# A change to a kernel

A Trainium2 kernel in raw Bass. Each change is traced through the code before it is run; then its result is given, and at the end why.

## The inputs

From the reference program:

~~~python
kernel_name = 'mk_decoder_preln_d1_seqx_r8_404d3a'
~~~

The reference program's inputs, by name, type and shape:

~~~text
x: float32 [4, 256, 256]
ctx_2048: float32 [4, 256, 256]
L0_attn_w_qkv: float32 [768, 256]
L0_attn_w_o: float32 [256, 256]
L0_ffn_w1: float32 [1024, 256]
L0_ffn_b1: float32 [1024]
L0_ffn_w2: float32 [256, 1024]
L0_ffn_b2: float32 [256]
~~~

## The kernel

This version passes the check below. Parts that the changes do not touch are left out, as marked.

~~~python
from contextlib import ExitStack
import concourse.bass as bass
from concourse import mybir
ALU = mybir.AluOpType
ACT = mybir.ActivationFunctionType
AX = mybir.AxisListType
F32 = mybir.dt.float32
F32R = mybir.dt.float32r
BF16 = mybir.dt.bfloat16
P = 128
MAXROW = 96
NEG = -1.0e30
ROUND = 12582912.0
EPS_LN = 1e-5
EPS_RMS = 1e-6
EPS_Q = 1e-5
S_RING = 2
# ... lines 18 to 20 left out
        self.u, self.kind, self.b, self.c, self.heads, self.first = u, kind, b, c, heads, first
        self.end = first + heads
def plan(B):
    units, first = [], 0
    for kind, heads in (("self", 8), ("cross", 4)):
        for b in range(B):
            for c in range(2):
                units.append(Unit(len(units), kind, b, c, heads, first))
                first += heads
    n1 = 2 * B
    dense = {u: [] for u in range(-1, len(units) + 3)}
    for b in range(1, B):
        dense[2 * b - 2].append(("qkv", b))
# ... lines 34 to 50 stand in the diff
    H2 = 8
    HD2 = S // H2
    INNER = w1.shape[0]
    C = S // P
    J = INNER // P
    SCALE1 = float(HD) ** -0.5
    SCALE2 = float(HD2) ** -0.5
    HC = H // 2
    R1, R2 = HD, HD2
    assert C == 2 and D == 2 * P and 3 * R2 == MAXROW and 3 * R1 <= MAXROW
    units, dense, stack_slot = plan(B)
    NU = len(units)
    gen_of, n = {}, 0
    def count(piece):
        nonlocal n
        for i in range(GEN_USES[piece[0]]):
            gen_of[piece + (i,)] = n
            n += 1
# ... lines 69 to 74 stand in the diff
        for piece in dense[u]:
            count(piece)
    with ExitStack() as stack:
        def sb(name, shape, dt=F32):
            return stack.enter_context(nc.sbuf_tensor(name, shape, dt))
        def sem(name):
            return stack.enter_context(nc.semaphore(name))
        ps_s = stack.enter_context(nc.psum_tensor("ps_s", [P, S_RING, 512], F32))
        ps_t = stack.enter_context(nc.psum_tensor("ps_t", [P, T_RING, 512], F32))
        ps_v = stack.enter_context(nc.psum_tensor("ps_v", [P, 512], F32))
        ps_g = stack.enter_context(nc.psum_tensor("ps_g", [P, 2, 512], F32))
# ... lines 86 to 94 stand in the diff
        wo_raw = sb("wo_raw", [P, 2, D])
        wqkv_t = sb("wqkv_t", [P, 2, 3 * D])
        wo_t = sb("wo_t", [P, 2, D])
        w_raw = sb("w_raw", [P, INNER * D // P])
        w_sign = sb("w_sign", [P, INNER * D // P], BF16)
        w1_t = sb("w1_t", [P, 2, INNER], BF16)
        w2_t = sb("w2_t", [P, J, D], BF16)
        w_abs = sb("w_abs", [P, 2])
        w_mean = sb("w_mean", [P, 2])
        b1_all = sb("b1_all", [P, INNER])
        b2_all = sb("b2_all", [P, D])
        stats = sb("stats", [P, 3, B, C, 6])
        mv = sb("mv", [P, 3, B, C, 2])
        var_e = sb("var_e", [P, 3, B, C])
        rstd = sb("rstd", [P, 3, B, C])
# ... lines 110 to 114 left out
        k_hi = sb("k_hi", [P, C, S], F32R)
        k_lo = sb("k_lo", [P, C, S], F32R)
        v_pad = sb("v_pad", [P, 2, C, H, 32])
        q_st = sb("q_st", [P, 2, HC, C, S], F32R)
        k_st = sb("k_st", [P, 2, HC, C, S], F32R)
# ... lines 120 to 126 stand in the diff
        y2_lo = sb("y2_lo", [P, C, D], F32R)
        ctx_raw = sb("ctx_raw", [P, 2, C, D])
        ctx_t = sb("ctx_t", [P, B, 2, S])
        ctx_st = sb("ctx_st", [MAXROW, H2, D])
        def cross(st, b):
            return st[:, b // 2].rearrange("p (b h) c t -> p b (h c) t", b=2)[:, b % 2]
        def cross_free(eng, b):
            eng.wait_ge(s["t_full"], units[2 * (B - 2 + b // 2) + 1].end)
        y3_q = sb("y3_q", [P, C, D], BF16)
        y3_t = sb("y3_t", [P, 2, S], BF16)
        sc = sb("sc", [P, B, 16, C])
        hid = v_pad[:].rearrange("p a c h e -> p a (c h e)")
        junk = sb("junk", [P, INNER], BF16)
        h_q = w_sign[:].rearrange("p (c i) -> p c i", c=C)
        h_m = w_raw[:, 0:INNER]
        y3 = w_raw[:, INNER:INNER + C * D].rearrange("p (c f) -> p c f", c=C)
# ... lines 143 to 157 stand in the diff
            s[name] = [sem(f"{name}{b}") for b in range(B)]
        x_in = [s[f"x_in{b}"] for b in range(B)]
        row_in = [s["row_in0"], s["row_in1"]]
        gen_full = [s["gen_full0"], s["gen_full1"]]
        gen_free = [s["gen_free0"], s["gen_free1"]]
        def gen(piece, i=0):
            k = gen_of[piece + (i,)]
            return k, ps_g[:, k % 2, :]
        def wait_gen_free(eng, k):
            if k >= 2:
                eng.wait_ge(gen_free[k % 2], k // 2)
        def wait_gen_done(eng, piece, i=0):
            k = gen_of[piece + (i,)]
            eng.wait_ge(gen_free[k % 2], k // 2 + 1)
        def wait_gen_full(eng, k):
            eng.wait_ge(gen_full[k % 2], k // 2 + 1)
# ... lines 174 to 187 left out
        l_seq = {(0, b): b + 1 for b in range(B)}
# ... lines 189 to 194 left out
        def _(sp):
            def load_ctx(b):
                if b >= 2:
                    wait_gen_done(sp, ("ctx_t", b - 2))
                sp.dma_start(ctx_raw[:, b % 2], ctx[b].rearrange("(c p) n -> p c n", p=P)).then_inc(s["ctx_in"][b], 16)
                if b >= 1:
                    sp.wait_ge(s["k2_ready"], b)
                for g in range(3):
# ... lines 203 to 208 stand in the diff
                                                       ((k_hi, k_lo, k_hi), k_st, "k_stacked"))):
                    wait_gen_done(sp, ("qkv", b), 1 + i)
                    for g, part in enumerate(parts):
                        sp.dma_start(
                            st[R1 * g:R1 * (g + 1), b % 2].bitcast(F32), part[:].bitcast(F32)
                        ).then_inc(s[done][b], 16)
            def y2_store(b):
                sp.wait_ge(s["y2_hi_ready"], b + 1)
                sp.dma_start(scratch[b, 0].rearrange("(c p) f -> p c f", p=P),
                             y2_hi[:].bitcast(F32)).then_inc(s["y2_out"][b], 16)
                sp.wait_ge(s["y2_lo_ready"], b + 1)
# ... lines 220 to 227 left out
            def max_rows(un):
                wait_gen_done(sp, ("max", un.u))
                if un.kind == "self":
                    dst = q_st[MAXROW:MAXROW + 1, un.b % 2, :, un.c, :]
                else:
                    dst = cross(q_st, un.b)[MAXROW:MAXROW + 1, 4 * un.c:4 * un.c + 4, :]
                sp.dma_start(dst.bitcast(F32), neg[0:un.heads, un.u % 2].bitcast(F32)).then_inc(row_in[un.u % 2], 16)
            sp.dma_start(xs[:, 0], x[0].rearrange("(c p) f -> p c f", p=P)).then_inc(x_in[0], 16)
            sp.dma_start(wq_raw[:], w_qkv.rearrange("(o p) f -> p o f", p=P)).then_inc(s["wqkv_in"], 16)
            for b in range(1, B):
                sp.dma_start(xs[:, b], x[b].rearrange("(c p) f -> p c f", p=P)).then_inc(x_in[b], 16)
# ... lines 239 to 245 stand in the diff
            sp.dma_start(b2_all[:], bass.AP(tensor=b2.tensor, offset=b2.offset, ap=[[0, P], [1, D]])).then_inc(s["bias_in"], 16)
            for u in range(-1, NU + 3):
                for b in stack_slot.get(u, ()):
                    y2_stack(b)
                if u + 1 < NU:
                    max_rows(units[u + 1])
# ... lines 252 to 258 stand in the diff
                    if piece == "w1_t":
                        sp.wait_ge(s["sign_done"], 1)
                        sp.dma_start(w_raw[:].rearrange("p (o f) -> p o f", o=C),
                                     w2.rearrange("(o p) f -> p o f", p=P)).then_inc(s["w2_in"], 16)
                    if piece == "ffn_down":
                        for c in range(C):
                            wait_gen_done(sp, ("ffn_down", b), C + c)
                            sp.dma_start(out[b, c * P:(c + 1) * P, :], xs[:, b, c, :]).then_inc(s["out_stored"], 16)
            sp.wait_ge(s["out_stored"], 16 * B * C)
        @block.gpsimd
        def _(pool):
            steps = [0]
            def link(ins):
                steps[0] += 1
# ... lines 273 to 311 stand in the diff
                        pool.tensor_tensor(y2_lo[:], y2[:], y2_hi[:].bitcast(F32), ALU.subtract).then_inc(s["y2_lo_ready"], 1)
# ... lines 313 to 327 stand in the diff
            def link(ins):
                steps[0] += 1
                ins.then_inc(s["act_step"], 1)
                act.wait_ge(s["act_step"], steps[0])
            def weights(w, w_in, col, t_dst):
# ... lines 333 to 335 left out
                for i in range(2):
                    k, tile = gen((w, 0), i)
                    wait_gen_full(act, k)
                    act.activation(t_dst(i), tile.bitcast(BF16).rearrange("p (j o) -> p j o", j=J),
                                   ACT.Copy).then_inc(gen_free[k % 2], 1)
            def qkv(b):
                k, tile = gen(("qkv", b), 0)
                wait_gen_full(act, k)
                act.activation(x_t[:], tile.rearrange("p (f t) -> p f t", f=2), ACT.Copy).then_inc(gen_free[k % 2], 1)
                for i, (hi, stacked, ready) in enumerate(((q_hi, "q_stacked", "q_hi_ready"), (k_hi, "k_stacked", "k_hi_ready"))):
                    k, tile = gen(("qkv", b), 1 + i)
                    wait_gen_full(act, k)
                    if b >= 1:
                        act.wait_ge(s[stacked][b - 1], 48)
                    act.activation(hi[:], tile.rearrange("p (c t) -> p c t", c=C), ACT.Copy).then_inc(s[ready], 1)
                k, tile = gen(("qkv", b), 3)
                wait_gen_full(act, k)
# ... lines 353 to 359 stand in the diff
                act.activation(dst[:, :, :, 1, HD:2 * HD], src[:, :, :, 1, :], ACT.Copy).then_inc(gen_free[k % 2], 1)
            def exps(un):
                if un.u >= 2:
                    act.wait_ge(s["pv_full"], un.u - 1)
                for i in range(un.heads):
                    t = un.first + i
                    act.wait_ge(s["t_full"], t + 1)
# ... lines 367 to 376 stand in the diff
                                   accum_out=sc[:, b, 10, c:c + 1]).then_inc(s["sq_done"], 1)
                    act.wait_ge(s["sq_done"], C * b + c + 1)
            def piece_of(piece, b):
                if piece == "qkv":
                    qkv(b)
                if piece == "wo_t":
                    k, tile = gen((piece, 0))
                    wait_gen_full(act, k)
                    act.activation(wo_t[:], tile.rearrange("p (e o) -> p e o", e=2), ACT.Copy).then_inc(gen_free[k % 2], 1)
                if piece == "w1_t":
                    weights("w1_t", "w1_in", 0, lambda i: w1_t[:, i, :].rearrange("p (j o) -> p j o", j=J))
                if piece == "w2_t":
                    weights("w2_t", "w2_in", 1, lambda i: w2_t[:, :, i * P:(i + 1) * P])
                    k, tile = gen((piece, 0), 2)
                    wait_gen_full(act, k)
                    act.activation(w_mean[:], tile[:, 0:2], ACT.Copy, scale=1.0 / (INNER * D)).then_inc(gen_free[k % 2], 1)
                if piece == "ctx_t":
# ... lines 394 to 407 stand in the diff
                        act.activation(h_t[:, c], tile.bitcast(BF16).rearrange("p (j t) -> p j t", j=J),
                                       ACT.Copy).then_inc(gen_free[k % 2], 1)
            for i in range(3):
                k, tile = gen(("wqkv_t", 0), i)
                wait_gen_full(act, k)
                src = tile.rearrange("p (f o) -> p f o", f=2)
                dst = wqkv_t[:, :, i * D:(i + 1) * D]
                if i < 2:
                    for f in range(2):
                        last = act.activation(dst[:, f].rearrange("p (c d h) -> p c h d", c=C, d=HD),
                                              src[:, f].rearrange("p (c h d) -> p c h d", c=C, d=HD), ACT.Copy)
                else:
                    last = act.activation(dst, src, ACT.Copy)
# ... lines 421 to 426 stand in the diff
                    piece_of(piece, b)
        @block.vector
        def _(dve):
            steps = [0]
            def link(ins):
# ... lines 432 to 441 stand in the diff
                dve.tensor_scalar(var_e[:, l, b, :], mv[:, l, b, :, 1], EPS_LN, None, ALU.add).then_inc(s["var_ready"], 1)
            def normalise(l, b, dst):
                dve.wait_ge(s["rstd_ready"], l_seq[(l, b)])
                for c in range(C):
                    last = dve.tensor_scalar(dst[:, c, :], xs[:, b, c, :], mv[:, l, b, c, 0:1],
                                             rstd[:, l, b, c:c + 1], ALU.subtract, ALU.mult)
                return last
            def norm1(b):
                if b >= 1:
                    wait_gen_done(dve, ("qkv", b - 1))
                normalise(0, b, y1).then_inc(s["y1_ready"], 1)
            def qkv(b):
                for i, (hi, lo, stacked, ready) in enumerate((
                        (q_hi, q_lo, "q_stacked", "q_hi_ready"),
                        (k_hi, k_lo, "k_stacked", "k_hi_ready"))):
                    k, tile = gen(("qkv", b), 1 + i)
                    wait_gen_full(dve, k)
                    dve.wait_ge(s[ready], b + 1)
                    if b >= 1:
                        dve.wait_ge(s[stacked][b - 1], 48)
                    dve.tensor_tensor(lo[:], tile.rearrange("p (c t) -> p c t", c=C), hi[:].bitcast(F32),
# ... lines 463 to 480 stand in the diff
                if un.u >= 2:
# ... lines 482 to 503 stand in the diff
                if b >= 1:
                    dve.wait_ge(s["y2_out"][b - 1], 32)
                dve.tensor_copy(y2_hi[:], y2[:]).then_inc(s["y2_hi_ready"], 1)
            def hi_context(b):
# ... lines 508 to 587 stand in the diff
                        ffn_norm(b)
                    if piece == "ffn_up":
# ... lines 590 to 597 stand in the diff
                k, tile = gen(piece, i)
                wait_gen_free(pe, k)
                if idn is identb:
                    tile = tile.bitcast(BF16)
                at = 0
                for src, rows in blocks:
                    last = pe.transpose(tile[0:rows, at:at + P], src, idn[:])
                    at += P
                last.then_inc(gen_full[k % 2], 1)
            def products(piece, i, groups):
                k, tile = gen(piece, i)
                wait_gen_free(pe, k)
                for a, e, terms in groups:
                    for j, (lhs, rhs) in enumerate(terms):
                        last = pe.matmul(tile[:, a:e], lhs, rhs, start=(j == 0), stop=(j == len(terms) - 1))
                last.then_inc(gen_full[k % 2], 1)
            def qkv(b):
                pe.wait_ge(s["y1_ready"], b + 1)
                turns(("qkv", b), 0, [(y1[:, c, f * P:(f + 1) * P], P) for f in range(2) for c in range(C)])
                wait_gen_done(pe, ("qkv", b))
# ... lines 618 to 624 left out
            def scores(un, i):
                h = un.first + i
                q, k = stack_tiles(un)[i]
                if h >= S_RING:
# ... lines 629 to 639 stand in the diff
                q, k = stack_tiles(un)[i]
                if t >= T_RING:
                    pe.wait_ge(s["exp_done"], t - T_RING + 1)
# ... lines 643 to 657 stand in the diff
                        for r in range(2):
                            for n in range(2):
                                for g in range(4):
# ... lines 661 to 665 left out
                                    last = pe.matmul(ps_v[32 * g:32 * g + 32, a:o + 256], lhs, rhs,
                                                     start=(r == 0 and n == 0), stop=(r == 1 and n == 1))
                    else:
                        for n in range(2):
                            for g in range(4):
                                at = (4 * un.c + g) * 32
                                lhs = ones[:, 0:32] if den else ctx_t[:, un.b, n, at:at + 32]
                                last = pe.matmul(ps_v[32 * g:32 * g + 32, o:o + 256], lhs,
                                                 prob(un, g)[:, n * 256:(n + 1) * 256], start=(n == 0), stop=(n == 1))
                last.then_inc(s["pv_full"], 1)
            def piece_of(piece, b):
# ... lines 677 to 686 left out
                if piece == "w2_t":
                    pe.wait_ge(s["sign_done"], 2)
                    w = w_sign[:].rearrange("p (c j q) -> p c j q", c=C, j=J)
                    for c in range(C):
                        turns((piece, 0), c, [(w[:, c, j, :], P) for j in range(J)], identb)
                    products((piece, 0), 2, [(0, 2, [(ones[:], w_abs[:])])])
                if piece == "ctx_t":
                    pe.wait_ge(s["ctx_in"][b], 16)
# ... lines 695 to 713 stand in the diff
                        pe.wait_ge(s["hq_ready"], C * b + c + 1)
                        turns((piece, b), c, [(h_q[:, c, j * P:(j + 1) * P], P) for j in range(J)], identb)
                    wait_gen_done(pe, ("w2_t", 0), 1)
# ... lines 717 to 719 left out
            pe.wait_ge(s["const_ready"], 1)
# ... lines 721 to 723 left out
            wait_gen_done(pe, ("wqkv_t", 0), 2)
            qkv(0)
            for u in range(-1, NU + 3):
                un = units[u] if 0 <= u < NU else None
                nx = units[u + 1] if u + 1 < NU else None
                if nx and nx.kind == "self" and nx.c == 0:
                    pe.wait_ge(s["q_stacked"][nx.b], 48)
                    pe.wait_ge(s["k_stacked"][nx.b], 48)
                if nx and nx.kind == "cross" and nx.c == 0:
                    pe.wait_ge(s["q2_in"][nx.b], 48)
                    pe.wait_ge(s["k2_ready"], nx.b + 1)
                if un:
                    pe.wait_ge(row_in[u % 2], 16 * (u // 2 + 1))
                for i in range(8):
                    if un and i < un.heads:
# ... lines 739 to 744 stand in the diff
                    turns(("max", nx.u), 0, [(mx[:, nx.u % 2, m * step:(m + 1) * step], step) for m in range(2)])
                for piece, b in dense[u]:
                    piece_of(piece, b)
# ... lines 748 to 750 left out
def kernel(**inputs):
# ... lines 752 to 756 left out
    for name in _INS:
        a = np.ascontiguousarray(inputs[name])
        arrays[f"in_{name}"] = a
        args.append(nc.dram_tensor(f"in_{name}", a.shape, mybir.dt.from_np(a.dtype), kind="ExternalInput").ap())
# ... lines 761 to 766 left out
~~~

## The check

Each version is built for the chip and then run in the instruction-level simulator with its race detector on. The run must end, and the outputs must be finite and agree with the reference within bounds. A version can fail by a data race, a semaphore race, a deadlock, NaN or inf, wrong values, a read of memory that it has not written, or a refusal by the build. The simulator fills memory that was never written with NaN and refuses most reads of bytes that still belong to an earlier tile.

## Change 1, to the kernel above

~~~diff
--- before.py
+++ after.py
@@ -34,17 +34,19 @@
     dense[-1].append(("wo_t", 0))
     for b in range(B):
         dense[2 * b + 3].append(("proj", b))
+        dense[2 * b + 4].append(("norm2", b))
         dense[n1 - 2 + b].append(("ctx_t", b))
-        dense[n1 + 2 * b + 2].append(("ffn_norm", b))
-        dense[n1 + 2 * b + 3].append(("ffn_up", b))
-        dense[n1 + 2 * b + 4].append(("ffn_down", b))
+    for b in range(B):
+        last = n1 + 2 * b + 1
+        dense[last + 1].append(("ffn_norm", b))
+        dense[last + 2].append(("ffn_up", b))
+        dense[last + 3].append(("ffn_down", b))
     dense[1].append(("w1_t", 0))
     dense[3].append(("w2_t", 0))
-    stack_slot = {n1 - 2 + b: [b] for b in range(B - 1)}
-    stack_slot[n1 + 2] = [B - 1]
+    stack_slot = {n1 - 2: [0], n1 - 1: [1], n1 + 1: [2], n1 + 3: [3]}
     return units, dense, stack_slot
-GEN_USES = {"wqkv_t": 3, "wo_t": 1, "ctx_t": 1, "w1_t": 2, "w2_t": 3, "qkv": 4, "proj": 1,
-            "ffn_norm": 1, "ffn_up": 4, "ffn_down": 4}
+GEN_USES = {"wqkv_t": 3, "wo_t": 1, "ctx_t": 1, "w1_t": 2, "w2_t": 3, "qkv": 4, "proj": 1, "norm2": 0,
+            "ffn_norm": 0, "ffn_up": 5, "ffn_down": 4}
 def decoder(nc, x, ctx, w_qkv, w_o, w1, b1, w2, b2, out, scratch):
     B, S, D = x.shape
     H, HD = 16, D // 16
@@ -69,6 +71,10 @@
     count(("wqkv_t", 0))
     count(("qkv", 0))
     for u in range(-1, NU + 3):
+        if 0 < u <= NU:
+            for i in range(2):
+                gen_of[("den", u - 1, i)] = n
+                n += 1
         if u + 1 < NU:
             gen_of[("max", u + 1, 0)] = n
             n += 1
@@ -86,9 +92,9 @@
         xs = sb("xs", [P, B, C, D])
         ident = sb("ident", [P, P])
         identb = sb("identb", [P, P], BF16)
-        mask_s = sb("mask_s", [P, P], BF16)
-        mask_t = sb("mask_t", [P, P], BF16)
-        half = sb("half", [P, 2])
+        identr = sb("identr", [P, P], F32R)
+        mask = sb("mask", [P, C, P], F32R)
+        expo = sb("expo", [P, 2, 2])
         ones = sb("ones", [P, P])
         pair_ones = sb("pair_ones", [P, 2, 32])
         wq_raw = sb("wq_raw", [P, 6, D])
@@ -120,7 +126,9 @@
         mx = sb("mx", [P, 2, 16])
         neg = sb("neg", [HC, 2, S], F32R)
         probs = sb("probs", [P, 2, HC * 384])
-        rec = sb("rec", [P, S])
+        summed = sb("summed", [P, 2, 512])
+        rec = sb("rec", [P, C, 8])
+        rec_rows = sb("rec_rows", [P, C, P])
         ret = sb("ret", [P, S])
         attn_t = sb("attn_t", [P, 2, C, S])
         y2_hi = sb("y2_hi", [P, C, D], F32R)
@@ -143,15 +151,15 @@
         y3_m = w_raw[:, INNER + C * D:INNER + 2 * C * D].rearrange("p (c f) -> p c f", c=C)
         h_t = sb("h_t", [P, C, J, P], BF16)
         names = """x2b_ready x_in0 x_in1 x_in2 x_in3 wqkv_in wo_in w1_in w2_in bias_in
-            const_ready const_step pads_ready
+            const_ready const_step pads0_ready pads1_ready v_pad_ready mask_done sum_ready rec_ready
             gen_full0 gen_full1 gen_free0 gen_free1
-            s_full s_free t_full exp_done pv_full pv_free
+            s_full s_free t_full exp_done pv_full attended
               sign_done
             y1_ready  q_hi_ready  k_hi_ready  v_ready
              row_in0 row_in1
             var_ready rstd_ready y2_hi_ready y2_lo_ready k2_hi_ready k2_ready
-             scale1_in scale1_out  y3q_ready   gelu_done sq_done
-            scale2_in scale2_out hq_ready   out_stored
+             peak1_ready scale1_out  y3q_ready   gelu_done sq_done
+            peak2_ready scale2_out round2_done hq_ready   out_stored
             dve_step act_step pool_step""".split()
         s = {name: sem(name) for name in names}
         for name in ("q_stacked", "k_stacked", "ctx_in", "ctx_st_in", "y2_out", "q2_in"):
@@ -203,6 +211,8 @@
                     sp.dma_start(ctx_st[R2 * g:R2 * (g + 1)],
                                  ctx[b].rearrange("(h d) n -> d h n", d=R2)).then_inc(s["ctx_st_in"][b], 16)
             def restack(b):
+                if b == 1:
+                    sp.wait_ge(s["pads1_ready"], 2)
                 if b >= 2:
                     sp.wait_ge(s["t_full"], units[2 * (b - 2) + 1].end)
                 for i, (parts, st, done) in enumerate((((q_hi, q_hi, q_lo), q_st, "q_stacked"),
@@ -239,7 +249,7 @@
             sp.dma_start(wo_raw[:], w_o.rearrange("(o p) f -> p o f", p=P)).then_inc(s["wo_in"], 16)
             sp.dma_start(w_raw[:].rearrange("p (o f) -> p o f", o=J),
                          w1.rearrange("(o p) f -> p o f", p=P)).then_inc(s["w1_in"], 16)
-            sp.wait_ge(s["pads_ready"], 2)
+            sp.wait_ge(s["pads0_ready"], 2)
             restack(0)
             load_ctx(0)
             sp.dma_start(b1_all[:], bass.AP(tensor=b1.tensor, offset=b1.offset, ap=[[0, P], [1, INNER]])).then_inc(s["bias_in"], 16)
@@ -252,7 +262,7 @@
                 for piece, b in dense[u]:
                     if piece == "qkv":
                         restack(b)
-                    if piece == "proj":
+                    if piece == "norm2":
                         y2_store(b)
                     if piece == "ctx_t" and b + 1 < B:
                         load_ctx(b + 1)
@@ -273,39 +283,70 @@
                 ins.then_inc(s["pool_step"], 1)
                 pool.wait_ge(s["pool_step"], steps[0])
             pool.memset(ident[:], 0.0).then_inc(s["const_step"], 1)
-            pool.memset(half[:], -0.5)
-            pool.memset(mask_s[:], 0.0).then_inc(s["const_step"], 1)
-            pool.memset(mask_t[:], 0.0).then_inc(s["const_step"], 1)
+            pool.memset(expo[:, 0, :], -0.5)
+            pool.memset(expo[:, 1, :], -1.0)
             pool.memset(ones[:], 1.0)
             pool.memset(pair_ones[:], 0.0).then_inc(s["const_step"], 1)
-            pool.wait_ge(s["const_step"], 4)
+            pool.memset(ret[:, 0:P], 0.0).then_inc(s["const_step"], 1)
+            pool.wait_ge(s["const_step"], 3)
             link(pool.affine_select(out=ident[:], in_=ident[:], compare_op=ALU.not_equal, fill=1.0, base=0,
-                               pattern=[[-1, P]], channel_multiplier=1))
+                                    pattern=[[-1, P]], channel_multiplier=1))
             pool.tensor_copy(identb[:], ident[:])
-            pool.affine_select(out=mask_s[:], in_=mask_s[:], compare_op=ALU.is_ge, fill=NEG, base=0,
-                               pattern=[[-1, P]], channel_multiplier=1)
-            pool.affine_select(out=mask_t[:], in_=mask_t[:], compare_op=ALU.is_ge, fill=NEG, base=0,
-                               pattern=[[1, P]], channel_multiplier=-1)
+            pool.tensor_copy(identr[:], ident[:])
+            for c in range(C):
+                pool.affine_select(out=mask[:, c, :], in_=ret[:, 0:P], compare_op=ALU.is_ge, fill=NEG, base=0,
+                                   pattern=[[-1, P]], channel_multiplier=1)
             pool.memset(pair_ones[:, 0, 0:16], 1.0)
             pool.memset(pair_ones[:, 1, 16:32], 1.0).then_inc(s["const_ready"], 1)
+            link(pool.memset(k_st[:, 0].bitcast(F32), 0.0))
+            link(pool.memset(k_st[MAXROW:MAXROW + 1, 0].bitcast(F32), 1.0))
+            pool.sem_inc(s["pads0_ready"], 1)
             splits = [0]
             def lo_context(b):
                 pool.wait_ge(s["k2_hi_ready"], b + 1)
                 k2 = cross(k_st, b)[R2:2 * R2]
                 pool.wait_ge(s["y2_lo_ready"], splits[0])
+                pool.wait_ge(s["mask_done"], masks[0])
+                pool.wait_ge(s["rstd_ready"], roots[0])
                 pool.tensor_tensor(k2, ctx_st[R2:2 * R2], k2.bitcast(F32), ALU.subtract).then_inc(s["k2_ready"], 1)
                 pool.wait_ge(s["k2_ready"], b + 1)
+            masks, roots = [0], [0]
+            def causal(un):
+                for i in range(0, un.heads, 2):
+                    pool.wait_ge(s["exp_done"], un.first + i + 2)
+                    p = probs[:, un.u % 2, i * 384:(i + 2) * 384].rearrange("p (h w) -> p h w", h=2)[:, :, 0:2 * P]
+                    p = p.rearrange("p h (c m) -> p h c m", c=C)
+                    pool.affine_select(out=p, in_=p, compare_op=ALU.is_ge, fill=0.0, base=0,
+                                       pattern=[[0, 2], [0, C], [1, P]], channel_multiplier=-1).then_inc(s["mask_done"], 1)
+                    masks[0] += 1
             def inverse_root(l, b):
                 pool.wait_ge(s["var_ready"], l_seq[(l, b)])
-                pool.tensor_tensor(rstd[:, l, b, :], var_e[:, l, b, :], half[:], ALU.pow).then_inc(s["rstd_ready"], 1)
+                pool.tensor_tensor(rstd[:, l, b, :], var_e[:, l, b, :], expo[:, 0, :], ALU.pow).then_inc(s["rstd_ready"], 1)
+                roots[0] = l_seq[(l, b)]
+            def quant_scale(b, peak, rms, root_dim, w, g, a):
+                v = sc[:, b]
+                link(pool.tensor_tensor(v[:, 3, :], v[:, peak, :], v[:, rms, :], ALU.mult))
+                link(pool.tensor_scalar(v[:, 4, :], v[:, 3, :], 1.0 / root_dim, EPS_Q, ALU.mult, ALU.max))
+                link(pool.tensor_tensor(v[:, 5, :], v[:, 4, :], expo[:, 1, :], ALU.pow))
+                link(pool.tensor_scalar(v[:, a, :], v[:, 4, :], w_mean[:, w:w + 1], 1.0 / 127.0, ALU.mult, ALU.mult))
+                link(pool.tensor_tensor(v[:, 3, :], v[:, 5, :], v[:, rms, :], ALU.mult))
+                return pool.tensor_scalar(v[:, g, :], v[:, 3, :], 127.0 / root_dim, None, ALU.mult)
             for b in range(B):
                 inverse_root(0, b)
+                if b == 0:
+                    link(pool.memset(k_st[:, 1].bitcast(F32), 0.0))
+                    link(pool.memset(k_st[MAXROW:MAXROW + 1, 1].bitcast(F32), 1.0))
+                    pool.sem_inc(s["pads1_ready"], 1)
             for u in range(-1, NU + 3):
+                if 0 <= u < NU and units[u].kind == "self":
+                    causal(units[u])
                 for piece, b in dense[u]:
+                    v = sc[:, b]
                     if piece == "ctx_t":
                         lo_context(b)
                     if piece == "proj":
                         inverse_root(1, b)
+                    if piece == "norm2":
                         pool.wait_ge(s["y2_hi_ready"], b + 1)
                         if b >= 1:
                             pool.wait_ge(s["y2_out"][b - 1], 32)
@@ -313,15 +354,24 @@
                         splits[0] = b + 1
                     if piece == "ffn_norm":
                         inverse_root(2, b)
-                        pool.wait_ge(s["scale1_in"], b + 1)
-                        pool.tensor_tensor(sc[:, b, 1, :], sc[:, b, 0, :], half[:], ALU.pow).then_inc(s["scale1_out"], 1)
-                        pool.wait_ge(s["bias_in"], 32)
+                        pool.wait_ge(s["rstd_ready"], l_seq[(2, b)])
+                        link(pool.tensor_tensor(v[:, 3, :], mv[:, 2, b, :, 1], rstd[:, 2, b, :], ALU.mult))
+                        link(pool.tensor_tensor(v[:, 4, :], v[:, 3, :], rstd[:, 2, b, :], ALU.mult))
+                        link(pool.tensor_scalar(v[:, 0, :], v[:, 4, :], EPS_RMS, None, ALU.add))
+                        link(pool.tensor_tensor(v[:, 1, :], v[:, 0, :], expo[:, 0, :], ALU.pow))
+                        if b == 0:
+                            wait_gen_done(pool, ("w2_t", 0), 2)
+                            pool.wait_ge(s["bias_in"], 32)
+                        pool.wait_ge(s["peak1_ready"], b + 1)
+                        quant_scale(b, 2, 1, D ** 0.5, 0, 6, 9).then_inc(s["scale1_out"], 1)
                         for c in range(C):
                             pool.tensor_tensor(xs[:, b, c, :], xs[:, b, c, :], b2_all[:], ALU.add).then_inc(s["x2b_ready"], 1)
                     if piece == "ffn_up":
-                        for c in range(C):
-                            pool.wait_ge(s["scale2_in"], C * b + c + 1)
-                            pool.tensor_tensor(sc[:, b, 8, c:c + 1], sc[:, b, 7, c:c + 1], half[:, 0:1], ALU.pow).then_inc(s["scale2_out"], 1)
+                        pool.wait_ge(s["sq_done"], C * (b + 1))
+                        link(pool.tensor_scalar(v[:, 7, :], v[:, 10, :], 1.0 / INNER, EPS_RMS, ALU.mult, ALU.add))
+                        link(pool.tensor_tensor(v[:, 8, :], v[:, 7, :], expo[:, 0, :], ALU.pow))
+                        pool.wait_ge(s["peak2_ready"], C * (b + 1))
+                        quant_scale(b, 11, 8, INNER ** 0.5, 1, 12, 13).then_inc(s["scale2_out"], 1)
         @block.scalar
         def _(act):
             steps = [0]
@@ -353,7 +403,7 @@
                 if b >= 2:
                     act.wait_ge(s["pv_full"], 2 * b - 2)
                 if b == 0:
-                    act.wait_ge(s["pads_ready"], 2)
+                    act.wait_ge(s["v_pad_ready"], 1)
                 dst = v_pad[:, b % 2].rearrange("p t (g r) e -> p t g r e", r=2)
                 src = tile.rearrange("p (t g r d) -> p t g r d", t=C, r=2, d=HD)
                 act.activation(dst[:, :, :, 0, 0:HD], src[:, :, :, 0, :], ACT.Copy)
@@ -367,10 +417,15 @@
                     src = ps_t[:, t % T_RING, P:512] if un.kind == "self" else ps_t[:, t % T_RING, :]
                     act.activation(prob(un, i), src, ACT.Exp,
                                    scale=SCALE1 if un.kind == "self" else SCALE2).then_inc(s["exp_done"], 1)
+            def sums(un):
+                act.wait_ge(s["pv_full"], un.u + 1)
+                if un.u >= 2:
+                    act.wait_ge(s["attended"], un.u - 1)
+                act.activation(summed[:, un.u % 2], ps_v[:], ACT.Copy).then_inc(s["sum_ready"], 1)
             def ffn_up(b):
                 for c in range(C):
                     for i in range(2):
-                        wait_gen_done(act, ("ffn_up", b), 2 * c + i)
+                        wait_gen_done(act, ("ffn_up", b), 1 + 2 * c + i)
                     act.activation(hid[:, c, :], hid[:, c, :], ACT.Gelu).then_inc(s["gelu_done"], 1)
                     act.wait_ge(s["gelu_done"], C * b + c + 1)
                     act.activation(junk[:], hid[:, c, :], ACT.Square,
@@ -394,14 +449,17 @@
                     k, tile = gen((piece, b))
                     wait_gen_full(act, k)
                     act.activation(ctx_t[:, b], tile.rearrange("p (k t) -> p k t", k=2), ACT.Copy).then_inc(gen_free[k % 2], 1)
-                if piece == "ffn_norm":
+                if piece == "ffn_up":
                     k, tile = gen((piece, b))
                     wait_gen_full(act, k)
                     act.activation(y3_t[:], tile[:, 0:256].bitcast(BF16).rearrange("p (f t) -> p f t", f=2),
                                    ACT.Copy).then_inc(gen_free[k % 2], 1)
-                if piece == "ffn_up":
                     ffn_up(b)
                 if piece == "ffn_down":
+                    act.wait_ge(s["scale2_out"], b + 1)
+                    for c in range(C):
+                        act.activation(hid[:, c, :], hid[:, c, :], ACT.Copy, scale=sc[:, b, 12, c:c + 1],
+                                       bias=ROUND).then_inc(s["round2_done"], 1)
                     for c in range(C):
                         k, tile = gen((piece, b), c)
                         wait_gen_full(act, k)
@@ -421,6 +479,8 @@
                 last.then_inc(gen_free[k % 2], 1)
             qkv(0)
             for u in range(-1, NU + 3):
+                if 0 < u <= NU:
+                    sums(units[u - 1])
                 if 0 <= u < NU:
                     exps(units[u])
                 for piece, b in dense[u]:
@@ -432,10 +492,9 @@
                 steps[0] += 1
                 ins.then_inc(s["dve_step"], 1)
                 dve.wait_ge(s["dve_step"], steps[0])
+            def row_stats(l, b, c):
+                return dve.bn_stats(stats[:, l, b, c, :], xs[:, b, c, :])
             def variance(l, b):
-                for c in range(C):
-                    last = dve.bn_stats(stats[:, l, b, c, :], xs[:, b, c, :])
-                link(last)
                 for c in range(C):
                     last = dve.bn_aggr(mv[:, l, b, c, :], stats[:, l, b, c, :])
                 link(last)
@@ -463,18 +522,17 @@
                                       ALU.subtract).then_inc(gen_free[k % 2], 1)
                 if b + 1 < B:
                     norm1(b + 1)
-            def maxima(un):
-                for i in range(un.heads):
-                    h = un.first + i
-                    dve.wait_ge(s["s_full"], h + 1)
-                    tile = ps_s[:, h % S_RING, :]
-                    if un.kind == "self":
-                        dve.tensor_reduce(mx[:, un.u % 2, i:i + 1], tile[:, 0:P], AX.X, ALU.max)
-                        last = dve.tensor_reduce(mx[:, un.u % 2, 8 + i:9 + i], tile[:, 256:512], AX.X, ALU.max)
-                    else:
-                        last = dve.tensor_reduce(mx[:, un.u % 2, 0:8].rearrange("p (m h) -> p m h", m=2)[:, :, i],
-                                                 tile.rearrange("p (m n) -> p m n", m=2), AX.X, ALU.max)
-                    last.then_inc(s["s_free"], 1)
+            def maximum(un, i):
+                h = un.first + i
+                dve.wait_ge(s["s_full"], h + 1)
+                tile = ps_s[:, h % S_RING, :]
+                if un.kind == "self":
+                    dve.tensor_reduce(mx[:, un.u % 2, i:i + 1], tile[:, 0:P], AX.X, ALU.max)
+                    last = dve.tensor_reduce(mx[:, un.u % 2, 8 + i:9 + i], tile[:, 256:512], AX.X, ALU.max)
+                else:
+                    last = dve.tensor_reduce(mx[:, un.u % 2, 0:8].rearrange("p (m h) -> p m h", m=2)[:, :, i],
+                                             tile.rearrange("p (m n) -> p m n", m=2), AX.X, ALU.max)
+                last.then_inc(s["s_free"], 1)
             def negated(un):
                 k, tile = gen(("max", un.u))
                 wait_gen_full(dve, k)
@@ -482,22 +540,39 @@
                     dve.wait_ge(row_in[un.u % 2], 16 * (un.u // 2))
                 dve.tensor_scalar(neg[0:un.heads, un.u % 2], tile[0:un.heads, 0:256], -1.0, None,
                                   ALU.mult).then_inc(gen_free[k % 2], 1)
+            def denominators(un):
+                k, tile = gen(("den", un.u), 0)
+                wait_gen_full(dve, k)
+                step = P // un.heads
+                dve.reciprocal(rec[:, :, 0:un.heads], tile[:, 0:256].rearrange("p (c h d) -> p c h d", c=C, d=step)[:, :, :, 0]
+                               ).then_inc(gen_free[k % 2], 1)
+                wait_gen_done(dve, ("den", un.u), 0)
+                dve.tensor_copy(rec_rows[:].rearrange("p c (h d) -> p c h d", d=step),
+                                rec[:, :, 0:un.heads].unsqueeze(3).to_broadcast([P, C, un.heads, step])
+                                ).then_inc(s["rec_ready"], 1)
             def attended(un):
-                dve.wait_ge(s["pv_full"], un.u + 1)
-                link(dve.reciprocal(rec[:], ps_v[:, 256:512]))
-                if un.kind == "self":
-                    dve.tensor_tensor(attn_t[:, un.b % 2, un.c, :], ps_v[:, 0:256], rec[:], ALU.mult).then_inc(s["pv_free"], 1)
-                else:
-                    dve.tensor_tensor(ret[:], ps_v[:, 0:256], rec[:], ALU.mult).then_inc(s["pv_free"], 1)
-                    dve.wait_ge(s["pv_free"], un.u + 1)
+                k, tile = gen(("den", un.u), 1)
+                wait_gen_full(dve, k)
+                dst = attn_t[:, un.b % 2, un.c, :] if un.kind == "self" else ret[:]
+                dve.tensor_tensor(dst, tile[:, 0:256], summed[:, un.u % 2, 0:256], ALU.mult).then_inc(gen_free[k % 2], 1)
+                wait_gen_done(dve, ("den", un.u), 1)
+                if un.kind == "cross":
                     link(dve.tensor_tensor(xs[:, un.b, un.c, :], xs[:, un.b, un.c, :], ret[:], ALU.add))
+                    link(row_stats(2, un.b, un.c))
+                    if un.c == C - 1:
+                        variance(2, un.b)
+                dve.sem_inc(s["attended"], 1)
             def proj(b):
                 k, tile = gen(("proj", b))
                 wait_gen_full(dve, k)
                 dve.tensor_tensor(xs[:, b], tile.rearrange("p (c f) -> p c f", c=C), xs[:, b],
                                   ALU.add).then_inc(gen_free[k % 2], 1)
                 wait_gen_done(dve, ("proj", b))
+                for c in range(C):
+                    last = row_stats(1, b, c)
+                link(last)
                 variance(1, b)
+            def norm2(b):
                 if b >= 1:
                     dve.wait_ge(s["y2_lo_ready"], b)
                 link(normalise(1, b, y2))
@@ -508,80 +583,72 @@
                 dve.wait_ge(s["ctx_st_in"][b], 48)
                 cross_free(dve, b)
                 dve.tensor_copy(cross(k_st, b)[0:MAXROW], ctx_st[:]).then_inc(s["k2_hi_ready"], 1)
-            def quant_scale(b, cs, rms, peak, root_dim, w, g, a):
+            def ffn_norm(b):
+                link(normalise(2, b, y3))
+                dve.tensor_reduce(sc[:, b, 2, :], y3, AX.X, ALU.max, apply_absolute_value=True).then_inc(s["peak1_ready"], 1)
+            def ffn_up(b):
                 v = sc[:, b]
-                link(dve.tensor_tensor(v[:, 3, cs], v[:, peak, cs], v[:, rms, cs], ALU.mult))
-                link(dve.tensor_scalar(v[:, 4, cs], v[:, 3, cs], 1.0 / root_dim, EPS_Q, ALU.mult, ALU.max))
-                link(dve.reciprocal(v[:, 5, cs], v[:, 4, cs]))
-                link(dve.tensor_scalar(v[:, a, cs], v[:, 4, cs], w_mean[:, w:w + 1], 1.0 / 127.0, ALU.mult, ALU.mult))
-                link(dve.tensor_tensor(v[:, 3, cs], v[:, 5, cs], v[:, rms, cs], ALU.mult))
-                link(dve.tensor_scalar(v[:, g, cs], v[:, 3, cs], 127.0 / root_dim, None, ALU.mult))
-            def ffn_norm(b):
-                v = sc[:, b]
-                variance(2, b)
-                link(normalise(2, b, y3))
-                link(dve.tensor_tensor(v[:, 3, :], mv[:, 2, b, :, 1], rstd[:, 2, b, :], ALU.mult))
-                link(dve.tensor_tensor(v[:, 4, :], v[:, 3, :], rstd[:, 2, b, :], ALU.mult))
-                dve.tensor_scalar(v[:, 0, :], v[:, 4, :], EPS_RMS, None, ALU.add).then_inc(s["scale1_in"], 1)
-                link(dve.tensor_reduce(v[:, 2, :], y3, AX.X, ALU.max, apply_absolute_value=True))
                 dve.wait_ge(s["scale1_out"], b + 1)
-                if b == 0:
-                    wait_gen_done(dve, ("w2_t", 0), 2)
-                quant_scale(b, slice(0, C), 1, 2, D ** 0.5, 0, 6, 9)
                 for c in range(C):
                     last = dve.tensor_scalar(y3_m[:, c, :], y3[:, c, :], v[:, 6, c:c + 1], ROUND, ALU.mult, ALU.add)
                 link(last)
                 dve.tensor_scalar(y3_q[:], y3_m, -ROUND, None, ALU.add).then_inc(s["y3q_ready"], 1)
-            def ffn_up(b):
-                v = sc[:, b]
                 if b == 0:
                     dve.wait_ge(s["bias_in"], 32)
                 for c in range(C):
                     for i in range(2):
-                        k, tile = gen(("ffn_up", b), 2 * c + i)
+                        k, tile = gen(("ffn_up", b), 1 + 2 * c + i)
                         wait_gen_full(dve, k)
-                        dst = hid[:, c, i * 512:(i + 1) * 512]
-                        dve.scalar_tensor_tensor(out=dst, in0=tile, scalar=v[:, 9, c:c + 1],
+                        dve.scalar_tensor_tensor(out=hid[:, c, i * 512:(i + 1) * 512], in0=tile, scalar=v[:, 9, c:c + 1],
                                                  in1=b1_all[:, i * 512:(i + 1) * 512], op0=ALU.mult,
                                                  op1=ALU.add).then_inc(gen_free[k % 2], 1)
                 for c in range(C):
-                    dve.wait_ge(s["sq_done"], C * b + c + 1)
-                    dve.tensor_scalar(v[:, 7, c:c + 1], v[:, 10, c:c + 1], 1.0 / INNER, EPS_RMS,
-                                      ALU.mult, ALU.add).then_inc(s["scale2_in"], 1)
-                    link(dve.tensor_reduce(v[:, 11, c:c + 1], hid[:, c, :], AX.X, ALU.max, apply_absolute_value=True))
-                    dve.wait_ge(s["scale2_out"], C * b + c + 1)
-                    quant_scale(b, slice(c, c + 1), 8, 11, INNER ** 0.5, 1, 12, 13)
-                    link(dve.tensor_scalar(h_m, hid[:, c, :], v[:, 12, c:c + 1], ROUND, ALU.mult, ALU.add))
-                    dve.tensor_scalar(h_q[:, c, :], h_m, -ROUND, None, ALU.add).then_inc(s["hq_ready"], 1)
-                    dve.wait_ge(s["hq_ready"], C * b + c + 1)
+                    dve.wait_ge(s["gelu_done"], C * b + c + 1)
+                    dve.tensor_reduce(v[:, 11, c:c + 1], hid[:, c, :], AX.X, ALU.max,
+                                      apply_absolute_value=True).then_inc(s["peak2_ready"], 1)
             def ffn_down(b):
+                for c in range(C):
+                    dve.wait_ge(s["round2_done"], C * b + c + 1)
+                    dve.tensor_scalar(h_q[:, c, :], hid[:, c, :], -ROUND, None, ALU.add).then_inc(s["hq_ready"], 1)
                 for c in range(C):
                     k, tile = gen(("ffn_down", b), C + c)
                     wait_gen_full(dve, k)
                     dve.wait_ge(s["x2b_ready"], C * b + c + 1)
                     dve.scalar_tensor_tensor(out=xs[:, b, c, :], in0=tile[:, 0:D], scalar=sc[:, b, 13, c:c + 1],
                                              in1=xs[:, b, c, :], op0=ALU.mult, op1=ALU.add).then_inc(gen_free[k % 2], 1)
-            dve.wait_ge(x_in[0], 16)
-            variance(0, 0)
-            dve.memset(v_pad[:], 0.0)
-            dve.memset(q_st[:, 0].bitcast(F32), 0.0)
-            dve.memset(q_st[:, 1].bitcast(F32), 0.0)
+            def first_norm(b):
+                dve.wait_ge(x_in[b], 16)
+                for c in range(C):
+                    last = row_stats(0, b, c)
+                link(last)
+                variance(0, b)
+            dve.memset(q_st[:, 0].bitcast(F32), 0.0).then_inc(s["pads0_ready"], 1)
+            first_norm(0)
+            dve.memset(v_pad[:], 0.0).then_inc(s["v_pad_ready"], 1)
             norm1(0)
-            link(dve.memset(k_st[:].bitcast(F32), 0.0))
-            dve.memset(k_st[MAXROW:MAXROW + 1].bitcast(F32), 1.0).then_inc(s["pads_ready"], 2)
+            dve.memset(q_st[:, 1].bitcast(F32), 0.0).then_inc(s["pads1_ready"], 1)
             for b in range(1, B):
-                dve.wait_ge(x_in[b], 16)
-                variance(0, b)
+                first_norm(b)
             qkv(0)
             for u in range(-1, NU + 3):
-                if u + 1 < NU:
-                    maxima(units[u + 1])
-                    negated(units[u + 1])
+                nx = units[u + 1] if u + 1 < NU else None
+                old = units[u - 1] if 0 < u <= NU else None
+                for i in range(8):
+                    if nx and i < nx.heads:
+                        maximum(nx, i)
+                    if old and i == 1:
+                        denominators(old)
+                    if old and i == 3:
+                        attended(old)
+                if nx:
+                    negated(nx)
                 for piece, b in dense[u]:
                     if piece == "qkv":
                         qkv(b)
                     if piece == "proj":
                         proj(b)
+                    if piece == "norm2":
+                        norm2(b)
                     if piece == "ctx_t":
                         hi_context(b)
                     if piece == "ffn_norm":
@@ -590,8 +657,6 @@
                         ffn_up(b)
                     if piece == "ffn_down":
                         ffn_down(b)
-                if 0 <= u < NU:
-                    attended(units[u])
         @block.tensor
         def _(pe):
             def turns(piece, i, blocks, idn=ident):
@@ -629,11 +694,11 @@
                     pe.wait_ge(s["s_free"], h - S_RING + 1)
                 tile = ps_s[:, h % S_RING, :]
                 for m in range(2):
-                    last = pe.matmul(tile[:, m * 256:(m + 1) * 256], q[0:MAXROW, m * P:(m + 1) * P], k[0:MAXROW, :],
-                                     start=True, stop=(un.kind == "cross"))
-                    if un.kind == "self":
-                        a = m * 256 + m * P
-                        last = pe.matmul(tile[:, a:a + P], identb[:], mask_s[:], start=False, stop=True)
+                    last = pe.matmul(tile[:, m * 256:(m + 1) * 256], q[:, m * P:(m + 1) * P], k[:, :],
+                                     start=(m == 0), stop=(un.kind == "cross" and m == 1), skip_group_check=True)
+                if un.kind == "self":
+                    diagonal = bass.AP(tensor=tile.tensor, offset=tile.offset, ap=[list(tile.ap[0]), [256 + P, 2], [1, P]])
+                    last = pe.matmul(diagonal, identr[:], mask[:], start=False, stop=True, skip_group_check=True)
                 last.then_inc(s["s_full"], 1)
             def scores_t(un, i):
                 t = un.first + i
@@ -643,15 +708,21 @@
                 tile = ps_t[:, t % T_RING, :]
                 for n in ((1, 0) if un.kind == "self" else (0, 1)):
                     a = (1 - n) * 256 if un.kind == "self" else n * 256
-                    last = pe.matmul(tile[:, a:a + 256], k[0:MAXROW + 1, n * P:(n + 1) * P], q[0:MAXROW + 1, :],
-                                     start=True, stop=(un.kind == "cross"))
-                    if un.kind == "self":
-                        last = pe.matmul(tile[:, a + n * P:a + (n + 1) * P], identb[:], mask_t[:], start=False, stop=True)
+                    last = pe.matmul(tile[:, a:a + 256], k[:, n * P:(n + 1) * P], q[:, :], start=True, stop=True)
                 last.then_inc(s["t_full"], 1)
+            def denominators(un):
+                pe.wait_ge(s["sum_ready"], un.u + 1)
+                turns(("den", un.u), 0, [(summed[:, un.u % 2, 256 + c * P:256 + (c + 1) * P], P) for c in range(C)])
+            def spread(un):
+                pe.wait_ge(s["rec_ready"], un.u + 1)
+                turns(("den", un.u), 1, [(rec_rows[:, c, :], P) for c in range(C)])
             def values(un):
-                pe.wait_ge(s["exp_done"], un.end)
+                if un.kind == "self":
+                    pe.wait_ge(s["mask_done"], (un.u + 1) * 4)
+                else:
+                    pe.wait_ge(s["exp_done"], un.end)
                 if un.u >= 1:
-                    pe.wait_ge(s["pv_free"], un.u)
+                    pe.wait_ge(s["sum_ready"], un.u)
                 for den in range(2):
                     o = 256 * den
                     if un.kind == "self":
@@ -695,19 +766,18 @@
                     turns((piece, b), 0, [(ctx_raw[:, b % 2, c, n * P:(n + 1) * P], P) for n in range(2) for c in range(C)])
                 if piece == "proj":
                     wait_gen_done(pe, ("wo_t", 0))
-                    pe.wait_ge(s["pv_free"], 2 * b + 2)
+                    pe.wait_ge(s["attended"], 2 * b + 2)
                     products((piece, b), 0, [
                         (c * D, (c + 1) * D, [(attn_t[:, b % 2, e, c * P:(c + 1) * P], wo_t[:, e, :]) for e in range(2)])
                         for c in range(C)])
-                if piece == "ffn_norm":
+                if piece == "ffn_up":
                     pe.wait_ge(s["y3q_ready"], b + 1)
                     turns((piece, b), 0, [(y3_q[:, c, f * P:(f + 1) * P], P) for f in range(2) for c in range(C)], identb)
-                if piece == "ffn_up":
-                    wait_gen_done(pe, ("ffn_norm", b))
+                    wait_gen_done(pe, ("ffn_up", b))
                     wait_gen_done(pe, ("w1_t", 0), 1)
                     for c in range(C):
                         for i in range(2):
-                            products((piece, b), 2 * c + i, [
+                            products((piece, b), 1 + 2 * c + i, [
                                 (0, 512, [(y3_t[:, f, c * P:(c + 1) * P], w1_t[:, f, i * 512:(i + 1) * 512]) for f in range(2)])])
                 if piece == "ffn_down":
                     for c in range(C):
@@ -739,6 +809,10 @@
                         scores_t(un, i)
                     if nx and i < nx.heads:
                         scores(nx, i)
+                    if 0 < u <= NU and i == 1:
+                        denominators(units[u - 1])
+                    if 0 < u <= NU and i == 3:
+                        spread(units[u - 1])
                 if nx:
                     pe.wait_ge(s["s_free"], nx.end)
                     step = nx.heads
~~~

### Trace

1. The diff, in order.
- plan: adds `norm2` at 2b+4 and rewrites the ffn slots and `stack_slot`.
- GEN_USES and `count`: two `den` turns per unit in the ps_g ring; `ffn_up` takes 5.
- SBUF: `identr`, `mask`, `expo`, `summed`, `rec`, `rec_rows`.
- Semaphores: `pads0_ready`, `pads1_ready`, `v_pad_ready`, `mask_done`, `sum_ready`, `rec_ready`, `attended`, `peak1_ready`, `peak2_ready`, `round2_done`.
- SP: pad waits, and `y2_store` under `norm2`.
- Pool: constants, k_st pads, `causal` on probs, `quant_scale`.
- ACT: `sums`, rounding of `hid`.
- DVE: `maximum` interleaved with `denominators` and `attended`, stats moved, `norm2`, shorter ffn.
- PE: 128-row scores, one diagonal mask matmul, no mask in `scores_t`, `denominators`, `spread`, new `values` waits.

2. Slots, B=4, n1=8, NU=16. proj at 3,5,7,9; norm2 at 4,6,8,10; ctx_t at 6..9; ffn_norm at 10,12,14,16; up at 11,13,15,17; down at 12,14,16,18. The loop ends at 18, so all run. Stacks at 6,7,9,11 follow stores at 4,6,8,10. Unit 8 is scored at u=7, units 12 and 14 at u=11 and 13, each after its stack. `variance(2,b)` runs in DVE slot 10+2b, after proj(3) in slot 9, so var_ready keeps the order of proj then ffn_norm.

3. ps_g ring. PE order in slot u is den 0 (i==1), den 1 (i==3), max, dense; `count` uses the same order. Do PE and DVE block each other? Slot 1: both handle heads 0 and 1, PE transposes, DVE takes `maximum(nx,1)` and then the reciprocal and copy. PE scores(2), (3) need s_free for heads 0 and 1, already given. `spread` needs rec_ready, given before DVE takes head 2. At u=16 neither `nx` nor `un` exists, and both engines still reach i==1 and i==3. No cycle.

4. ps_v. `values(u)` waits `sum_ready >= u`; ACT copies all of ps_v after `pv_full >= u+1`. `summed[u%2]` is rewritten after `attended >= u-1`, which counts unit u-2; its DVE read and both PE transposes are earlier. `rec_rows` is rewritten only after DVE has seen the previous den 1 gen_full. Closed.

5. Normaliser layout. Step is 16 for self, 32 for cross. The transpose puts queries on partitions, `[:, :, :, 0]` takes one replica per head, `rec_rows` repeats it, and the second transpose restores (head, d) rows over 256 queries. The DVE product has one PSUM input, legal under the Trainium skill's PSUM page.

6. Causal mask. Exp reads columns P:512: keys block 1 × queries 128..255, keys block 0 × queries 0..127, then the full block. `causal` takes 0:256 of 384 for two heads and keeps m-p>=0: both diagonal blocks. Four increments per unit; PE waits (u+1)*4, so 4 at first, 20 at unit 4, 32 at unit 7. The Pool wait on exp_done of the last head also orders columns 256:384. Pool slot u runs `causal` before its dense work, so the mask_done wait of values(3) does not depend on proj.

7. Score accumulation. m=0 has start=True and clears the bank; m=1 with start=False overwrites columns 256:512 because the bits are clear. The diagonal AP hits columns 0:128 and 384:512 and adds there. This agrees with the has_written rule of the Trainium skill's PSUM page.

8. Scores now use row 96. k_st row 96 is 1 and q_st row 96 is zero only on first use. Unit 4 therefore reads the negated row left by unit 0. Is the result wrong? The stale term is one constant per query: max' = max + stale, row 96 is replaced by -max', and `scores_t` gives s - max - stale. Softmax removes a per-query constant, so values stay equal unless the exponent passes about 88. With normalised inputs and SCALE1=0.25 that is unlikely; input magnitudes are not printed. Unmasked future keys are likewise only shifted, then filled with 0.

9. Is row 96 a race? The DMA for a unit waits its `max` gen to be done, after its scores; another unit's scores read another c or other tiles. The old row DMA was awaited through row_in. Rows 97..127 are zero from memsets covered by pads0 and pads1, each needing both increments.

10. Pool constants. const_step receives ident, pair_ones and ret, three, before the wait of 3. `ret` is rewritten by DVE only after PE work behind const_ready. `expo` is filled before the const_step memsets. All Pool operands are SBUF. lo_context also waits its own masks and roots.

11. ffn. sc 3..9 are linked on Pool; `w_mean` is covered by `wait_gen_done(pool, ("w2_t", 0), 2)`. DVE reads 6 and 9 after scale1_out. hid: gelu, then ACT square and DVE peak both read; Pool needs sq_done and peak2_ready at 2(b+1); ACT rounds in place after scale2_out; DVE subtracts after round2_done. Column 13 reaches DVE through that chain. y3 is rewritten in slot 12, after DVE used it in slot 11. Pool adds b2 to xs only after peak1_ready. Slot 12 holds down(0) then ffn_norm(1) on all queues, with no cross wait between them.

12. y2. norm2 waits y2_lo_ready b before y2, and y2_out[b-1] before y2_hi; Pool mirrors this. attn_t[b%2] is rewritten after proj(b-2) was consumed. `attended` is raised after the self result completes.

13. Space in bytes. Constants to pair_ones with xs: 11280. Weights, biases and stats bring 54240. Lines 110 to 114 are left out; five names (x_t, y1, y2, q_hi, q_lo) of 2048 would give 64480. k_hi, k_lo, v_pad, q_st, k_st: 142304. mx, neg, probs: 169056. summed, rec, rec_rows, ret, attn_t: 179360. y2_hi, y2_lo, ctx_raw, ctx_t, ctx_st: 203936. y3_q, y3_t, sc, junk, h_t: 212640. The Trainium skill's SBUF page gives about 208 KiB. It fits by about 200 bytes; rounding small tensors to 32 bytes adds 64. Tight, but inside.

14. Weighing. No race, cycle or value fault follows from the printed lines. The riskiest new access is the 128-row read of q_st with a stale row 96; the row_in wait orders it and softmax removes the per-query constant it leaves. The remaining doubts are the narrow space margin, the exponent range, and builder acceptance of an F32R output in `affine_select`. The forecast is a pass.

Verdict before the run: it passes the check (chance of passing: 77 in 100).

### Result

The version passed the check.

## Why change 1 passed

A near version failed with a data race:

~~~text
RaceCondition: Single-core race (core 0)
WRITE(w_raw) without proper synchronization with prior op READ(w_raw) which is Pool instruction #16, but this WRITE is only synchronized with Pool instructions through #4. The current op is SDMA packets on HWDGE queue of SP (qSPDynamicHW) engines 0,1,2,3,4,5,6,7,8,9,10,11,12,13,14,15 (#6 on engine 0).
Prior Instruction I-223 :  PL TensorScalarAffineSelect out=[dt.float32r@mask_set+128:[[256, 128], [1, 128]]] in=[R[Pool_val_-246811958_224], dt.float32@w_raw_set:[[2048, 128], [1, 128]]] base=0 pattern=[[-1, 128]] channel_multiplier=1 compare_op=AluOpType.is_ge fill_value=nan 
[cut]
~~~

From that version to this one (the hunks that bear on the fault; 5 others are left out):

~~~diff
--- before.py
+++ after.py
@@ -288,5 +288,5 @@
             pool.memset(ones[:], 1.0)
             pool.memset(pair_ones[:], 0.0).then_inc(s["const_step"], 1)
-            pool.memset(h_m[:, 0:P], 0.0).then_inc(s["const_step"], 1)
+            pool.memset(ret[:, 0:P], 0.0).then_inc(s["const_step"], 1)
             pool.wait_ge(s["const_step"], 3)
             link(pool.affine_select(out=ident[:], in_=ident[:], compare_op=ALU.not_equal, fill=1.0, base=0,
@@ -295,5 +295,5 @@
             pool.tensor_copy(identr[:], ident[:])
             for c in range(C):
-                pool.affine_select(out=mask[:, c, :], in_=h_m[:, 0:P], compare_op=ALU.is_ge, fill=NEG, base=0,
+                pool.affine_select(out=mask[:, c, :], in_=ret[:, 0:P], compare_op=ALU.is_ge, fill=NEG, base=0,
                                    pattern=[[-1, P]], channel_multiplier=1)
             pool.memset(pair_ones[:, 0, 0:16], 1.0)
~~~

The easiest break is the zeroed source of the causal mask. Pool writes `pool.memset(ret[:, 0:P], 0.0)` and reads it in `affine_select(out=mask[:, c, :], in_=ret[:, 0:P], ...)`. The only other printed writer of `ret` is DVE's cross `attended`. That follows PE work, and PE begins with `pe.wait_ge(s["const_ready"], 1)`, an increment on a Pool instruction after both selects.

The near version used `h_m[:, 0:P]`, and `h_m = w_raw[:, 0:INNER]`. SP loads w1 into `w_raw` before `sp.wait_ge(s["pads0_ready"], 2)`; no printed SP line before that load waits on Pool. The message names the Pool read of `w_raw` with output `mask_set+128`, the c=1 select, against an SP queue write, likely the w1 load. Why it says "through #4" is not explained by the printed lines.

The deciding rule is from the code and message: a write must be ordered after the earlier read of the same bytes. Five other hunks between the two versions are left out, and the message does not test what they change.

The other large risk is the shared start flag. `start=(m == 0)` clears the bank bits, m=1 overwrites its clear columns, and the diagonal adds at 0:128 and 384:512, as the Trainium skill's PSUM page states.

On a chip. No chip run of this version is shown, and a pass in the simulator leaves that open.

The trace in hindsight. The forecast was right. Step 10 decided it: `ret` is rewritten only behind const_ready. It never set this against `w_raw`, and no step traced `v_pad_ready`.

Step 10 is false in "`expo` is filled before the const_step memsets": the `ident` memset, which carries the first const_step, precedes both `expo` memsets; they precede only `pair_ones` and `ret`. Step 11 is false in "sc 3..9 are linked on Pool": column 6 is the returned, unlinked op, signalled by `scale1_out`.

Recounted and correct: slots, mask_done 4, 20, 32, and the sum of 212640 bytes. Step 13 assumed five names in left-out lines. Step 8's exponent range rested on unprinted input sizes; the pass settles it for these inputs, and settles space and the F32R select for the build.

To carry over. When a setup constant is built in a borrowed buffer, list every other writer of those bytes, aliases and early weight loads included. Check that each waits on the last setup read.
